# A change to a kernel

A Trainium2 kernel in raw Bass. Each change is traced through the code before it is run; then its result is given, and at the end why.

## The inputs

The reference program's inputs, by name, type and shape:

~~~text
x: float32 [12500, 128]
src: int32 [200000]
dst: int32 [200000]
edge_attr_4: float32 [200000, 4]
edge_attr_64: float32 [200000, 64]
edge_weight: float32 [200000]
node_vec1: float32 [12500, 1]
L0_gnn_W_self: float32 [128, 128]
L0_gnn_b_self: float32 [128]
L0_gnn_W_neigh: float32 [128, 128]
L0_gnn_b_neigh: float32 [128]
L0_gnn_scale: float32 [256]
L0_gnn_offset: float32 [256]
L1_gnn_W_sc0: float32 [32, 32]
L1_gnn_W_sc1: float32 [32, 32]
L1_gnn_W_l1_0: float32 [32, 32]
L1_gnn_W_l1_1: float32 [32, 32]
L1_gnn_W_fc1: float32 [64, 64]
L1_gnn_W_fc2: float32 [64, 128]
L1_gnn_W_l2_A0: float32 [32, 32]
L1_gnn_W_l2_B0: float32 [32, 32]
L1_gnn_W_l2_C1: float32 [32, 32]
L1_gnn_W_l2_D1: float32 [32, 32]
L1_gnn_W_l3_A: float32 [32, 1]
L1_gnn_W_l3_B: float32 [32, 1]
~~~

## The kernel

This version passes the check below. Parts that the changes do not touch are left out, as marked.

~~~python
import concourse.bass as bass
from concourse import mybir
from contextlib import ExitStack
F32 = mybir.dt.float32
I32 = mybir.dt.int32
ALU = mybir.AluOpType
ACT = mybir.ActivationFunctionType
AX = mybir.AxisListType
P = 128
N = 12500
E = 200000
D = 128
MUL = 32
EF = 64
TH = 4
HE = P * TH
TS = 2 * TH
SG = 2 * HE
NSG = -(-E // SG)
NFULL = E // SG
LAST = E - SG
TWICE = NFULL * SG - LAST
NH = 2 * NSG
W = 40
NT = max(N + W + 4, -(-N // 512) * 512)
FAR = 1.0e6
NP = P
CB = 4
BN = NP * CB
NB = -(-N // BN)
NPADB = NB * BN
PLAST = (N - (NB - 1) * BN) // CB
ROUND = 12582912.0
PI = 3.14159250
# ... lines 35 to 40 stand in the diff
HC = 2
HB = NP * HC
NHB = -(-N // HB)
HLAST = (N - (NHB - 1) * HB) // HC
def sweep(eng, body, first, last, lo, hi, ring=UN):
    for s in range(first, lo):
        body(s, s // ring, s % ring)
    with eng.Fori(lo // ring, hi // ring) as q:
        for j in range(ring):
            body(q * ring + j, q, j)
    for s in range(hi, last):
        body(s, s // ring, s % ring)
def at(s, q, j, back, ring=UN):
    return s - back, q + (j - back) // ring, (j - back) % ring
def settle(eng, mark):
    eng.sem_inc(mark, 1)
def done(eng, signal, step, back=0):
    if not isinstance(step, int) or step >= back:
        eng.wait_ge(signal, step - back + 1)
def uses(eng, signal, rnd, each):
    if not isinstance(rnd, int) or rnd > 0:
        eng.wait_ge(signal, rnd * each)
def refine(dve, v, r0, t, r, steps, m):
    dve.scalar_tensor_tensor(out=t[:, 0, :], in0=r0, scalar=-0.5, in1=v, op0=ALU.mult, op1=ALU.mult).then_inc(steps, 1)
    dve.wait_ge(steps, m * 3 + 1)
    dve.tensor_tensor(t[:, 1, :], t[:, 0, :], r0, ALU.mult).then_inc(steps, 1)
    dve.wait_ge(steps, m * 3 + 2)
    dve.scalar_tensor_tensor(out=r, in0=t[:, 1, :], scalar=1.5, in1=r0, op0=ALU.add, op1=ALU.mult).then_inc(steps, 1)
    dve.wait_ge(steps, m * 3 + 3)
def graph_layers(nc, a, out):
    with ExitStack() as ctx:
        def sb(name, shape, dt=F32):
            return ctx.enter_context(nc.sbuf_tensor(name, shape, dt))
        def sem(name):
            return ctx.enter_context(nc.semaphore(name))
        def bank(name, shape, scope):
            return scope.enter_context(nc.psum_tensor(name, shape, F32))
# ... lines 78 to 84 stand in the diff
        dstf = sb("dstf", [P, NH, TH])
        base0 = sb("base0", [P, NH])
        base = sb("base", [P, NH])
        base_i = sb("base_i", [1, NH], I32)
        lower = sb("lower", [P, P])
        spare = sb("spare", [P, 1])
        npass_i = sb("npass_i", [1, 1], I32)
        iota_f = sb("iota_f", [P, P])
        ident = sb("ident", [P, P])
        ones = sb("ones", [P, P])
        self_wT = sb("self_wT", [P, D])
        neigh_wT = sb("neigh_wT", [P, D])
        node_w = sb("node_w", [P, 2 * D])
        fc1_w = sb("fc1_w", [P, 2 * EF])
        fc2_w = sb("fc2_w", [P, 2 * D])
        lin_w = sb("lin_w", [P, 5, D])
        bias4 = sb("bias4", [1, 2, CB, D])
        vecs = sb("vecs", [P, 4, D])
        attr = sb("attr", [NP, NB * CB])
        attr_s = sb("attr_s", [NP, NB * CB])
        ZPART = NPAD * D // P // ZSPLIT
        assert ZPART * ZSPLIT * P == NPAD * D
        early = ctx.enter_context(ExitStack())
        offs = early.enter_context(nc.sbuf_tensor("offs_s", [P, D], F32))
        zeros = early.enter_context(nc.sbuf_tensor("zeros", [P, ZPART], F32))
        dst0 = early.enter_context(nc.sbuf_tensor("dst0", [P, NH, TH], F32))
        near0 = early.enter_context(nc.sbuf_tensor("near0", [P, NH], F32))
        near_i = early.enter_context(nc.sbuf_tensor("near_i", [1, NH], I32))
# ... lines 113 to 119 stand in the diff
            w_nat = tmp("w_nat", [P, 2, D])
            sc_f = tmp("sc_f", [P, D])
            lin_f = tmp("lin_f", [P, 4, D])
            ang_f = tmp("ang_f", [P, 1])
# ... lines 124 to 132 stand in the diff
            span1 = tmp("span1", [98, 1])
            tot = tmp("tot", [1, 4])
# ... lines 135 to 159 stand in the diff
                    sp.dma_start(rows[:, 2:4, :], a["L0_gnn_offset"].rearrange("(o b d) -> o b d", o=1, b=2)).then_inc(wts_in, 16)
                    sp.dma_start(brow[:, 0, :], a["L0_gnn_b_self"].rearrange("(o d) -> o d", o=1)).then_inc(wts_in, 16)
                    sp.dma_start(brow[:, 1, :], a["L0_gnn_b_neigh"].rearrange("(o d) -> o d", o=1)).then_inc(wts_in, 16)
                    sp.wait_ge(attr_z, 1)
                    sp.dma_start(attr_r[0:NB - 1, :, :].rearrange("b p c -> b (p c)"),
                                 a["node_vec1"][0:(NB - 1) * BN].rearrange("(b n) o -> b (n o)", b=NB - 1)).then_inc(wts_in, 16)
                    sp.dma_start(attr_r[NB - 1:NB, 0:PLAST, :].rearrange("b p c -> b (p c)"),
                                 a["node_vec1"][(NB - 1) * BN:N].rearrange("(b n) o -> b (n o)", b=1)).then_inc(wts_in, 16)
                @block.scalar
                def _(act):
                    act.wait_ge(zeroed, 5)
                    n = 0
                    def put(to, fro):
                        nonlocal n
                        act.dma_start(to, fro).then_inc(blk_in, 16)
                        n += 16
                    for r in range(2):
                        put(fc1_w[EF * r:EF * (r + 1), EF * r:EF * (r + 1)], a["L1_gnn_W_fc1"])
                        put(fc2_w[EF * r:EF * (r + 1), D * r:D * (r + 1)], a["L1_gnn_W_fc2"])
                    put(node_w[0:MUL, D:D + MUL], a["L1_gnn_W_l1_0"])
                    put(sc_f[0:MUL, 0:MUL], a["L1_gnn_W_sc0"])
                    put(lin_f[0:MUL, 0, 0:MUL], a["L1_gnn_W_l2_A0"])
                    put(ang_f[0:MUL, 0:1], a["L1_gnn_W_l3_A"])
                    for d in range(3):
                        c = MUL * (d + 1)
                        put(node_w[MUL + d:D:3, D + c:D + c + MUL], a["L1_gnn_W_l1_1"])
                        put(sc_f[MUL + d:D:3, c:c + MUL], a["L1_gnn_W_sc1"])
                        put(lin_f[c:c + MUL, 0, c:c + MUL], a["L1_gnn_W_l2_D1"])
                        put(lin_f[0:MUL, d + 1, c:c + MUL], a["L1_gnn_W_l2_C1"])
                        put(lin_f[c:c + MUL, d + 1, 0:MUL], a["L1_gnn_W_l2_B0"])
# ... lines 190 to 199 stand in the diff
                    pool.memset(zeros[:, :], 0.0).then_inc(z_set, 1)
                    pool.memset(fc1_w[:, :], 0.0).then_inc(zeroed, 1)
                    pool.memset(fc2_w[:, :], 0.0).then_inc(zeroed, 1)
                    pool.memset(node_w[:, :], 0.0).then_inc(zeroed, 1)
                    pool.memset(sc_f[:, :], 0.0).then_inc(zeroed, 1)
                    pool.memset(ident[:, :], 0.0).then_inc(idn, 1)
                    pool.iota(iota_i[:, :], pattern=[[1, P]], base=0, channel_multiplier=0).then_inc(idn, 1)
                    pool.iota(part_i[:, :], pattern=[[1, 1]], base=0, channel_multiplier=1).then_inc(idn, 1)
                    pool.memset(ones[:, :], 1.0).then_inc(idn, 1)
                    pool.wait_ge(idn, 1)
                    pool.affine_select(out=ident[:, :], in_=ident[:, :], compare_op=ALU.not_equal, fill=1.0,
                                       base=0, pattern=[[-1, P]], channel_multiplier=1).then_inc(idf, 1)
                @block.vector
                def _(dve):
                    step = 0
                    def link(ins):
                        nonlocal step
# ... lines 217 to 254 stand in the diff
                    dve.tensor_copy(base_i[:, :], base0[0:1, :])
# ... lines 256 to 261 stand in the diff
                    dve.tensor_tensor(offs[:, :], vecs[:, 2, :], vecs[:, 3, :], ALU.add)
                    link(dve.tensor_copy(attr[:, :].rearrange("p (b c) -> p c b", c=CB), ps_at[:, :, :]))
                    dve.tensor_scalar(attr_s[:, :], attr[:, :], float(MUL) ** -0.5, None, ALU.mult)
                    dve.wait_ge(blk_in, 16 * 26)
                    for d in range(3):
                        c = MUL * (d + 1)
                        dve.tensor_scalar(lin_f[c:c + MUL, d + 1, 0:MUL], lin_f[c:c + MUL, d + 1, 0:MUL],
                                          3.0 ** -0.5, None, ALU.mult)
                        dve.tensor_scalar(ang_f[c:c + MUL, 0:1], ang_f[c:c + MUL, 0:1],
                                          3.0 ** -0.5, None, ALU.mult)
                    dve.tensor_scalar(fc1_w[:, :], fc1_w[:, :], 1.0 / 8.0, None, ALU.mult)
                    link(dve.tensor_scalar(fc2_w[:, :], fc2_w[:, :], 1.0 / 8.0, None, ALU.mult))
                    dve.tensor_copy(node_w[:, 0:MUL], sc_f[:, 0:MUL])
                    dve.tensor_copy(node_w[:, MUL:D].rearrange("p (w d) -> p d w", d=3),
                                    sc_f[:, MUL:D].rearrange("p (d w) -> p d w", d=3))
                    dve.tensor_copy(lin_w[:, 4, :], ang_f[:, 0:1].to_broadcast([P, D]))
                    dve.tensor_copy(lin_w[:, 0:4, 0:MUL], lin_f[:, :, 0:MUL])
                    dve.tensor_copy(lin_w[:, 0:4, MUL:D].rearrange("p k (w d) -> p k d w", d=3),
                                    lin_f[:, :, MUL:D].rearrange("p k (d w) -> p k d w", d=3))
                @block.tensor
# ... lines 282 to 302 stand in the diff
        def used(b):
            return PLAST if isinstance(b, int) and b == NB - 1 else NP
        def flat(tile):
            return tile.rearrange("p c d -> p (c d)")
        def live(b):
            return not isinstance(b, int) or 0 <= b < NB
        def first_edge(eng, s):
            return min(s * SG, LAST) if isinstance(s, int) else eng.snap(s * SG)
        def edges_of(t, e0, tail):
            v = t[bass.ds(e0, SG)]
            return v.rearrange("(h p k) -> p h k", h=2, p=P) if not tail else \
                v.rearrange("(h p k) e -> p h (k e)", h=2, p=P)
        def live_sg(s):
            return not isinstance(s, int) or 0 <= s < NSG
        def live_self(b):
            return not isinstance(b, int) or 0 <= b < NHB
        assert NHB * UN == NSG
        with ExitStack() as s2:
            def tmp(name, shape, dt=F32):
                return s2.enter_context(nc.sbuf_tensor(name, shape, dt))
            def sem(name):
                return s2.enter_context(nc.semaphore(name))
            src_s = tmp("src_s", [P, UN, TS], I32)
            srow_s = tmp("srow_s", [P, UN, SG], I32)
# ... lines 327 to 329 left out
            rel = tmp("rel0", [P, 2, TH])
# ... lines 331 to 335 left out
            to_i = tmp("to_i", [P, UN, TS], I32)
            near = tmp("near", [W, 2, TS, P])
            vals = tmp("vals", [P, UN, TS, D])
            past = tmp("past", [P, NH, TH])
# ... lines 340 to 356 left out
            ps_self = bank("ps_self", [P, 2, HC, P], s2)
            ps_n = [bank(f"ps_n{i}", [W, TH, P], s2) for i in range(2)]
            ps_v = [bank(f"ps_v{i}", [P, TH, D], s2) for i in range(2)]
            ps_t = bank("ps_et", [P, TS // 2, P], s2)
            ps_h = [bank(f"ps_eh{i}", [P, TS // 2, P], s2) for i in range(2)]
            ld = [sem(f"n_ld{i}") for i in range(UN)]
            xw_ld = [sem(f"n_xw_ld{i}") for i in range(UN)]
            added = [sem(f"n_added{i}") for i in range(NTAB)]
# ... lines 365 to 376 left out
            sems0 = [x_ld, res_st, s_tr, s_xT, s_mm, s_relu, s_stat, s_var, s_keep, s_cen, s_hn, s_add, s_sd, s_rs, s_nw, s_res] + ld + xw_ld + added + e64_ld + hid_st + [e_tr, e_eT, e_fc1, e_sig, e_hid] + [n_srcf, n_rel, n_hot, n_same, n_before, n_away, n_away2, n_to, n_psn, n_near,
                                          n_psv, n_vals, n_scat, n_bases]
            PER = TS // NTAB
            npass = nc.values_load(npass_i[0:1, 0:1], min_val=1, max_val=N // W + 1)
            with nc.Fori(0, npass):
                with nc.Block() as block:
                    @block.sync
                    def _(sp):
                        def loads(s, q, j):
# ... lines 386 to 389 left out
                            settle(sp, passed)
                            done(sp, n_psv, s, UN)
                            settle(sp, passed)
                            sp.dma_start(src_s[:, j, :].rearrange("p (h k) -> p h k", h=2),
                                         edges_of(a["src"], e0, False)).then_inc(ld[j], 16)
                            sp.dma_start(srow_s[:, j, :],
                                         a["src"][bass.ds(e0, SG)].rearrange("(o e) -> o e", o=1).to_broadcast([P, SG])).then_inc(ld[j], 16)
# ... lines 397 to 405 left out
                        def self_used(b):
                            return HLAST if isinstance(b, int) and b == NHB - 1 else NP
# ... lines 408 to 424 left out
                        sweep(sp, body, 0, NSG + 2 * UN, 8, 192)
                        for i in range(UN):
                            sp.wait_ge(hid_st[i], 16 * len(range(i, NSG, UN)))
                        sp.wait_ge(res_st, 16 * NHB)
                    @block.vector
                    def _(dve):
                        def self_statistics(b):
# ... lines 432 to 436 left out
                            settle(dve, passed)
# ... lines 438 to 442 left out
                        def self_result(b):
# ... lines 444 to 447 left out
                            for c in range(HC):
                                last = dve.tensor_scalar(hn[:, c, :], h[:, c, :], mv[:, c, 0:1], rs[:, c:c + 1],
                                                         ALU.subtract, ALU.mult)
                            last.then_inc(s_cen, 1)
                            done(dve, s_cen, b)
                            dve.tensor_tensor(hn[:, :, :], hn[:, :, :], vecs[0:NP, 0, None, :].to_broadcast([NP, HC, D]),
                                              ALU.mult).then_inc(s_hn, 1)
# ... lines 455 to 459 left out
                            dve.tensor_tensor(res[:, :, :], hn[:, :, :], offs[:, None, :].to_broadcast([NP, HC, D]),
# ... lines 461 to 468 left out
                        def edge_part(s, q, j):
                            k = j % 2
                            rows = srow_s[:, j, :].rearrange("p (h e k) -> p h k e", h=2, k=TH)
# ... lines 472 to 475 left out
                            dve.tensor_tensor(rel[:, :, :], dst0[:, bass.ds(s * 2, 2), :],
                                              near0[:, bass.ds(s * 2, 2), None].to_broadcast([P, 2, TH]),
                                              ALU.subtract).then_inc(n_rel, 1)
                            done(dve, n_srcf, s)
                            done(dve, n_psn, s, 2)
                            for t in range(TS):
                                last = dve.tensor_scalar(same[:, k, t, :], rows[:, t // TH, t % TH, :], srcf[:, t:t + 1], None,
# ... lines 483 to 485 left out
                            for t in range(TS):
                                last = dve.tensor_scalar(hot[:, k, t, :], iota_f[:, 0:W],
                                                         rel[:, t // TH, t % TH:t % TH + 1], ew_s[:, j, t:t + 1],
                                                         ALU.is_equal, ALU.mult)
# ... lines 490 to 492 left out
                            for t in range(TS):
                                last = dve.scalar_tensor_tensor(out=junk[:, t, :], in0=rows[:, t // TH, t % TH, :],
                                                                scalar=srcf[:, t:t + 1], in1=lower[:, :],
                                                                op0=ALU.is_equal, op1=ALU.mult,
                                                                accum_out=before[:, t:t + 1])
                            last.then_inc(n_before, 1)
                            dve.tensor_scalar(away[:, 0, :], srcf[:, :], -1.0, spare[:, 0:1], ALU.mult, ALU.add).then_inc(n_away, 1)
                            done(dve, n_before, s)
                            done(dve, n_away, s)
                            dve.scalar_tensor_tensor(out=away[:, 1, :], in0=before[:, :], scalar=1.0, in1=away[:, 0, :],
                                                     op0=ALU.min, op1=ALU.mult).then_inc(n_away2, 1)
# ... lines 504 to 508 left out
                            dve.scalar_tensor_tensor(out=hid[:, j, :, :], in0=sig[:, k, :, :], scalar=1.679,
                                                     in1=ps_h[k][:, :, :], op0=ALU.mult, op1=ALU.mult).then_inc(e_hid, 1)
                        sweep(dve, body, 0, NSG + 3, 4, 192)
                        dve.tensor_scalar(base[:, :], base[:, :], float(W), None, ALU.add).then_inc(n_bases, 1)
                        dve.wait_ge(n_bases, 1)
                        dve.tensor_tensor(past[:, :, :], dst0[:, :, :], base[:, :, None].to_broadcast([P, NH, TH]),
                                          ALU.is_lt).then_inc(n_bases, 1)
                        dve.tensor_scalar(near0[:, :], base[:, :], float(N - W), None, ALU.min).then_inc(n_bases, 1)
                        dve.wait_ge(n_bases, 3)
                        dve.scalar_tensor_tensor(out=dst0[:, :, :], in0=past[:, :, :], scalar=FAR, in1=dst0[:, :, :],
                                                 op0=ALU.mult, op1=ALU.add).then_inc(n_bases, 1)
# ... lines 520 to 522 left out
                    def _(pe):
                        def body(s, q, j):
                            if live_sg(s):
# ... lines 526 to 528 left out
                                for t in range(TS // 2):
                                    last = pe.transpose(ps_t[:, t, :], e64_s[:, j, 2 * t:2 * t + 2, :].rearrange("p t e -> p (t e)"),
                                                        ident[:, :])
# ... lines 532 to 535 left out
                                for t in range(TS):
                                    last = pe.matmul(ps_n[t // TH][:, t % TH, :], hot[:, k, t, :], same[:, k, t, :],
# ... lines 538 to 543 left out
                            if live_sg(m):
# ... lines 545 to 548 left out
                                for t in range(TS):
                                    last = pe.matmul(ps_v[t // TH][:, t % TH, :], near[:, k, t, :], xw_s[:, i, t // TH, :],
                                                     start=True, stop=True)
                                last.then_inc(n_psv, 1)
                            if j == 3 and live_self(q):
                                uses(pe, x_ld, q + 1, 16)
                                done(pe, s_xT, q, 1)
                                for c in range(HC):
                                    last = pe.transpose(ps_self[:, 0, c, 0:NP], x_in[:, c, :], ident[0:NP, 0:NP])
                                last.then_inc(s_tr, 1)
                            if j == 0 and live_self(q - 1):
                                done(pe, s_xT, q - 1)
                                done(pe, s_relu, q - 1, 1)
                                pe.matmul(ps_self[0:NP, 1, :, :], ones[0:1, 0:NP], bias4[:, 0, 0:HC, :], start=True, stop=False,
# ... lines 563 to 567 left out
                        sweep(pe, body, 0, NSG + 1, 4, 192)
                    @block.scalar
                    def _(act):
                        def body(s, q, j):
                            if live_sg(s):
# ... lines 573 to 578 left out
                                act.copy(near[:, k, 0:TH, :], ps_n[0][:, :, :])
                                act.copy(near[:, k, TH:TS, :], ps_n[1][:, :, :]).then_inc(n_near, 1)
# ... lines 581 to 584 left out
                            if live_sg(m):
# ... lines 586 to 588 left out
                                act.copy(vals[:, i, 0:TH, :], ps_v[0][:, :, :])
                                act.copy(vals[:, i, TH:TS, :], ps_v[1][:, :, :]).then_inc(n_vals, 1)
                            if j == 3 and live_self(q):
                                uses(act, x_ld, q + 1, 16)
                                done(act, s_add, q, 1)
                                act.copy(x_keep[:, :, :], x_in[:, :, :]).then_inc(s_keep, 1)
                                done(act, s_tr, q)
                                done(act, s_mm, q, 1)
                                act.copy(xT[:, :, :], ps_self[:, 0, :, 0:NP]).then_inc(s_xT, 1)
                            if j == 0 and live_self(q - 1):
                                done(act, s_mm, q - 1)
                                done(act, s_cen, q - 1, 1)
                                act.activation(h[:, :, :], ps_self[0:NP, 1, :, :], ACT.Relu).then_inc(s_relu, 1)
                            if j == 1 and live_self(q - 1):
                                done(act, s_var, q - 1)
                                done(act, s_rs, q - 1, 1)
                                act.activation(sd[:, :], var[:, :], ACT.Sqrt).then_inc(s_sd, 1)
# ... lines 606 to 626 stand in the diff
                nc.all_engine_barrier(sems_to_clear=range(nums[0], nums[0] + len(nums)))
        early.close()
        table = sb("table", [P, 2, NT])
        with ExitStack() as s3:
            def tmp(name, shape, dt=F32):
                return s3.enter_context(nc.sbuf_tensor(name, shape, dt))
            b_in = tmp("b_in", [NP, UN, CB, D])
            t_in = tmp("t_in", [NP, TR, CB, D])
            blank = tmp("blank", [P, 2 * NT // NB])
            nT = tmp("nT", [P, 2, CB, NP])
            h = tmp("h_m", [NP, 2, CB, D])
            y = tmp("y_m", [NP, 2, CB, D])
            pack = tmp("pack", [NP, UN, CB, 2, D])
            f_sb = tmp("f_sb", [NP, UN, CB, D])
            x1T = tmp("x1T", [P, 2, CB, NP])
# ... lines 642 to 648 left out
            ps_m = [bank(f"ps_mm{i}", [NP, CB, D], s3) for i in range(2)]
            ps_n = bank("ps_mn", [P, CB, P], s3)
            ps_t = bank("ps_mt", [P, CB, P], s3)
            ps_f = [bank(f"ps_mf{i}", [NP, CB, 2 * D], s3) for i in range(2)]
# ... lines 653 to 667 left out
            with nc.Block() as block:
                @block.sync
                def _(sp):
# ... lines 671 to 679 left out
                    sweep(sp, body, 0, NB + 5, 16, 24, TR)
                @block.gpsimd
                def _(pool):
                    pool.memset(blank[:, :], 0.0).then_inc(m_blank, 1)
                    def body(b, q, j):
                        for t in range(1, NTAB):
                            m, r, i = at(b, q, j, 2 * t - 1, TR)
                            if live(m):
# ... lines 688 to 691 left out
                                settle(pool, passed)
# ... lines 693 to 696 left out
                        if live(m):
                            done(pool, m_cen, m)
                            done(pool, m_x1, m, 2)
                            pool.tensor_tensor(y[:, i % 2, :, :], h[:, i % 2, :, :],
                                               vecs[0:NP, 1, None, :].to_broadcast([NP, CB, D]), ALU.mult).then_inc(m_hs, 1)
# ... lines 702 to 704 left out
                    sweep(pool, body, 0, NB + 8, 16, 24, TR)
                @block.tensor
                def _(pe):
                    def body(s, q, j):
                        b = s
                        if live(b):
                            uses(pe, t_acc[j], q + 1, 16 * (NTAB - 1))
                            done(pe, m_nT, b, 1)
                            for c in range(CB):
                                last = pe.transpose(ps_n[:, c, :], t_in[:, j, c, :], ident[:, :])
                            last.then_inc(m_sum, 1)
                        b, r, i = at(s, q, j, 1, TR)
                        if live(b):
# ... lines 718 to 720 left out
                            pe.matmul(ps_m[k][:, :, :], ones[0:1, 0:NP], bias4[:, 1, :, :], start=True, stop=False,
# ... lines 722 to 727 left out
                        if live(m):
                            done(pe, m_x1, m)
                            done(pe, m_x1T, m, 1)
                            for c in range(CB):
                                last = pe.transpose(ps_t[:, c, 0:NP], pack[:, i % UN, c, 0, :], ident[0:NP, 0:NP])
# ... lines 733 to 740 left out
                    sweep(pe, body, 0, NB + 5, 8, 24, TR)
                @block.scalar
                def _(act):
# ... lines 744 to 750 left out
                    def body(b, q, j):
                        if live(b):
                            act.copy(clear[:, bass.ds(b * (2 * NT // NB), 2 * NT // NB)], blank[:, :]).then_inc(cleared, 1)
# ... lines 754 to 783 left out
                    sweep(act, body, 0, NB + 6, 8, 24)
                    for i in range(UN):
                        act.wait_ge(pk_st[i], 32 * len(range(i, NB, UN)))
                @block.vector
                def _(dve):
                    def statistics(m, rows, which, eps):
# ... lines 790 to 793 left out
                        settle(dve, passed)
# ... lines 795 to 800 left out
                    def centre(m, rows, to, which):
# ... lines 802 to 805 left out
                        for c in range(CB):
                            last = dve.tensor_scalar(to[:, c, :], rows[:, c, :], mv[:, which, c, 0:1], rs[:, which, c:c + 1],
                                                     ALU.subtract, ALU.mult)
# ... lines 809 to 824 left out
                    sweep(dve, body, 0, NB + 3, 8, 24)
        with ExitStack() as s4:
            def tmp(name, shape, dt=F32):
                return s4.enter_context(nc.sbuf_tensor(name, shape, dt))
            src_s = tmp("src_e", [P, UN, TS], I32)
# ... lines 830 to 832 left out
            rel = tmp("rel1", [P, 2, TH])
# ... lines 834 to 838 left out
            ps_w = [bank(f"ps_ew{i}", [P, TS, 4, MUL], s4) for i in range(2)]
            ps_u = [bank(f"ps_eu{i}", [P, 2, 4, W], s4) for i in range(2)]
            ps_c = [bank(f"ps_ec{i}", [P, 2, 2, W], s4) for i in range(2)]
# ... lines 842 to 851 left out
            with nc.Block() as block:
                @block.vector
                def _(dve):
# ... lines 855 to 857 left out
                    dve.wait_ge(cleared, NB)
            npass = nc.values_load(npass_i[0:1, 0:1], min_val=1, max_val=N // W + 1)
            with nc.Fori(0, npass):
                with nc.Block() as block:
                    @block.sync
                    def _(sp):
                        def body(s, q, j):
                            e0 = first_edge(sp, s)
                            uses(sp, gath[j], q, 16 * TS)
                            settle(sp, passed)
# ... lines 868 to 874 left out
                        sweep(sp, body, 0, NSG, 4, 192)
                    @block.gpsimd
                    def _(pool):
                        def body(s, q, j):
                            uses(pool, src_ld[j], q + 1, 16)
                            done(pool, e_prod, s, UN)
                            settle(pool, passed)
# ... lines 882 to 885 left out
                        sweep(pool, body, 0, NSG, 4, 192)
                        for i in range(UN):
                            pool.wait_ge(gath[i], 16 * TS * len(range(i, NSG, UN)))
                        pool.dma_reset(range(min(x.num for x in gath), max(x.num for x in gath) + 1))
                    @block.tensor
                    def _(pe):
                        def body(s, q, j):
# ... lines 893 to 901 left out
                            if live_sg(m):
# ... lines 903 to 906 left out
                                for t in range(TS):
                                    hf = t // TH
# ... lines 909 to 922 left out
                        sweep(pe, body, 0, NSG + 2, 4, 192)
                    @block.scalar
                    def _(act):
# ... lines 926 to 943 left out
                        sweep(act, body, 0, NSG + 1, 4, 192)
                    @block.vector
                    def _(dve):
                        def body(s, q, j):
                            if live_sg(s):
                                k = j % 2
                                done(dve, e_raw, s, 1)
                                dve.tensor_tensor(rel[:, :, :], dstf[:, bass.ds(s * 2, 2), :],
                                                  base[:, bass.ds(s * 2, 2), None].to_broadcast([P, 2, TH]),
                                                  ALU.subtract).then_inc(e_rel, 1)
                                done(dve, e_rel, s)
                                done(dve, e_hot, s, 2)
                                dve.tensor_tensor(raw[:, k, :, :], iota_f[:, None, 0:W].to_broadcast([P, TS, W]),
                                                  rel[:, :, :].rearrange("p h k -> p (h k)")[:, :, None].to_broadcast([P, TS, W]),
# ... lines 958 to 960 left out
                                for g in range(2):
                                    dve.tensor_tensor(prod[:, k, :, g, 0:MUL], ps_w[k][:, :, g, :], fg[:, j, :, 0:MUL], ALU.mult)
                                    last = dve.tensor_tensor(
                                        prod[:, k, :, g, MUL:D].rearrange("p t (d u) -> p t d u", d=3),
                                        ps_w[k][:, :, 2 + g, None, :].to_broadcast([P, TS, 3, MUL]),
                                        fg[:, j, :, MUL:D].rearrange("p t (d u) -> p t d u", d=3), ALU.mult)
# ... lines 967 to 978 left out
                        sweep(dve, body, 0, NSG + 3, 4, 192)
# ... lines 980 to 984 left out
                assert nums == list(range(nums[0], nums[0] + len(nums)))
                nc.all_engine_barrier(sems_to_clear=range(nums[0], nums[0] + len(nums)))
        with ExitStack() as s5:
            def tmp(name, shape, dt=F32):
                return s5.enter_context(nc.sbuf_tensor(name, shape, dt))
            sin_a = tmp("sin_a", [NP, NB * CB])
            cos_a = tmp("cos_a", [NP, NB * CB])
            ang_r = tmp("ang_r", [NB, NP, CB])
            th = tmp("th", [NP, NB * CB])
            k2 = tmp("k2", [NP, NB * CB])
            r1 = tmp("r1", [NP, 2, NB * CB])
            over = tmp("over", [NP, NB * CB])
            trig = tmp("trig", [NP, 2, NB * CB])
# ... lines 998 to 1009 left out
            ps_a = bank("ps_fa", [NP, CB, NB], s5)
            ps_c = [bank(f"ps_fc{i}", [NP, CB, D], s5) for i in range(2)]
# ... lines 1012 to 1014 left out
            with nc.Block() as block:
                @block.sync
                def _(sp):
# ... lines 1018 to 1021 left out
                    sp.dma_start(ang_r[:, :, :].rearrange("b p c -> b (p c)"), ang_d.rearrange("o (b n) -> (o b) n", b=NB)).then_inc(a_in, 16)
                @block.tensor
                def _(pe):
                    pe.wait_ge(a_in, 16)
                    for c in range(CB):
                        last = pe.transpose(ps_a[:, c, :], ang_r[:, :, c], ident[0:NB, 0:NB])
                    last.then_inc(a_T, 1)
                @block.vector
                def _(dve):
                    step = 0
                    def link(ins):
                        nonlocal step
                        step += 1
                        ins.then_inc(a_step, 1)
                        dve.wait_ge(a_step, step)
                    dve.wait_ge(a_T, 1)
                    link(dve.tensor_scalar(th[:, :].rearrange("p (b c) -> p c b", c=CB), ps_a[:, :, :], 0.1, None, ALU.mult))
                    link(dve.scalar_tensor_tensor(out=th[:, :], in0=th[:, :], scalar=1.0 / 32.0, in1=attr[:, :],
                                                  op0=ALU.mult, op1=ALU.mult))
                    link(dve.tensor_scalar(k2[:, :], th[:, :], 0.15915494309189535, ROUND, ALU.mult, ALU.add))
                    link(dve.tensor_scalar(k2[:, :], k2[:, :], ROUND, None, ALU.subtract))
                    for part in TWO_PI:
                        link(dve.scalar_tensor_tensor(out=th[:, :], in0=k2[:, :], scalar=-part, in1=th[:, :],
                                                      op0=ALU.mult, op1=ALU.add))
                    link(dve.tensor_scalar(r1[:, 0, :], th[:, :], PI, -PI, ALU.min, ALU.max))
                    link(dve.tensor_scalar(th[:, :], th[:, :], 1.5707963267948966, None, ALU.add))
                    link(dve.tensor_scalar(over[:, :], th[:, :], PI, -6.283185307179586, ALU.is_gt, ALU.mult))
                    link(dve.tensor_tensor(th[:, :], th[:, :], over[:, :], ALU.add))
# ... lines 1050 to 1052 left out
                    link(dve.tensor_tensor(sin_a[:, :], trig[:, 0, :], attr[:, :], ALU.mult))
                    link(dve.tensor_scalar(sin_a[:, :], sin_a[:, :], 1.0 / 32.0, None, ALU.mult))
# ... lines 1055 to 1061 left out
            with nc.Block() as block:
                @block.sync
                def _(sp):
# ... lines 1065 to 1067 left out
                    sweep(sp, body, UN, NB, UN, 24)
                @block.tensor
                def _(pe):
                    def body(b, q, j):
                        done(pe, f_y, b, 2)
                        for c in range(CB):
                            last = pe.transpose(ps_c[j % 2][:, c, :], table[:, 0, b * BN + c:(b + 1) * BN:CB], ident[:, :])
                        last.then_inc(f_tr, 1)
                    for b in range(NB):
                        body(b, b // UN, b % UN)
                @block.scalar
                def _(act):
# ... lines 1080 to 1096 left out
                    sweep(act, body, 0, NB + 2, 4, 24)
                    for i in range(UN):
                        act.wait_ge(o_st[i], 16 * len(range(i, NB, UN)))
                @block.vector
                def _(dve):
                    def body(b, q, j):
                        k = j % 2
                        if live(b):
                            uses(dve, xs_ld[j], q + 1, 16)
                            for c in range(CB):
                                last = dve.scalar_tensor_tensor(out=t_sb[:, c, :], in0=xs_in[:, j, c, 1, :],
                                                                scalar=cos_a[:, bass.ds(b * CB + c, 1)], in1=xs_in[:, j, c, 0, :],
                                                                op0=ALU.mult, op1=ALU.add)
# ... lines 1110 to 1113 left out
                            for c in range(CB):
                                last = dve.scalar_tensor_tensor(out=y[:, k, c, :], in0=ps_c[k][:, c, :],
                                                                scalar=sin_a[:, bass.ds(b * CB + c, 1)], in1=t_sb[:, c, :],
                                                                op0=ALU.mult, op1=ALU.add)
# ... lines 1118 to 1123 left out
                        if live(m):
# ... lines 1125 to 1128 left out
                            dve.scalar_tensor_tensor(out=nb[:, i % 2, :], in0=mv[:, i % 2, :, 0], scalar=-1.0,
                                                     in1=rs[:, i % 2, :], op0=ALU.mult, op1=ALU.mult).then_inc(f_nb, 1)
                        if live(b):
                            dve.wait_ge(f_st, b * 2 + 1)
                            settle(dve, passed)
# ... lines 1134 to 1139 left out
                    sweep(dve, body, 0, NB + 1, 4, 24)
_INS = ["x", "src", "dst", "edge_attr_4", "edge_attr_64", "edge_weight", "node_vec1", "L0_gnn_W_self", "L0_gnn_b_self",
# ... lines 1142 to 1157 left out
~~~

## The check

Each version is built for the chip and then run in the instruction-level simulator with its race detector on. The run must end, and the outputs must be finite and agree with the reference within bounds. A version can fail by a data race, a semaphore race, a deadlock, NaN or inf, wrong values, a read of memory that it has not written, or a refusal by the build. The simulator fills memory that was never written with NaN and refuses most reads of bytes that still belong to an earlier tile.

## Change 1, to the kernel above

~~~diff
--- before.py
+++ after.py
@@ -35,6 +35,7 @@
 TWO_PI = (6.28125, 1.9340515136718750e-3, 1.2556635e-6)
 NTAB = 4
 ZSPLIT = 6
+PAIRS = 3
 NPAD = 99 * P
 UN = 4
 TR = 8
@@ -78,7 +79,7 @@
         base_d = nc.dram_tensor("base_scratch", (N, D), F32, kind="Internal").ap()
         f_d = nc.dram_tensor("f_scratch", (NPADB, D), F32, kind="Internal").ap()
         xs_d = nc.dram_tensor("xs_scratch", (NPADB, 2 * D), F32, kind="Internal").ap()
-        passed, cleared, z_st = sem("passed"), sem("cleared"), sem("sums_zeroed")
+        passed, cleared, z_st = sem("passed"), sem("cleared"), [sem(f"sums_zeroed{i}") for i in range(NTAB)]
         sums_d = [nc.dram_tensor(f"sums_scratch{i}", (NPAD, D), F32, kind="Internal").ap() for i in range(NTAB)]
         ang_d = nc.dram_tensor("angle_scratch", (1, NPADB), F32, kind="Internal").ap()
         hid_d = nc.dram_tensor("hid_scratch", (NSG * P, TS // 2 * P), F32, kind="Internal").ap()
@@ -113,7 +114,9 @@
         with ExitStack() as s0:
             def tmp(name, shape, dt=F32):
                 return s0.enter_context(nc.sbuf_tensor(name, shape, dt))
-            dst_i = tmp("dst_i", [P, NH, TH], I32)
+            dst_i = tmp("dst_i", [98, 4, HE], I32)
+            dst_r = tmp("dst_r", [98, 4, HE])
+            own = tmp("own", [98, HE])
             iota_i = tmp("iota_i", [P, P], I32)
             part_i = tmp("part_i", [P, 1], I32)
             part_f = tmp("part_f", [P, 1])
@@ -124,9 +127,6 @@
             rows = tmp("rows", [1, 4, D])
             brow = tmp("brow", [1, 2, D])
             attr_r = tmp("attr_r", [NB, NP, CB])
-            lo_p = tmp("lo_p", [P, NH])
-            hi_p = tmp("hi_p", [P, NH])
-            last_m = tmp("last_m", [P, 2, TH])
             ext = tmp("ext", [98, 2, 4])
             diag = tmp("diag", [98, 4, 98])
             span = tmp("span", [98, 4])
@@ -135,25 +135,25 @@
             base_c = tmp("base_c", [1, NH])
             ps_w = bank("ps_w", [P, 2, D], s0)
             ps_at = bank("ps_at", [NP, CB, NB], s0)
-            ps_lo = bank("ps_lo", [98, 4, P], s0)
-            ps_hi = bank("ps_hi", [98, 4, P], s0)
-            ps_b = bank("ps_b", [P, NH], s0)
+            ps_bs = bank("ps_bs", [P, NH + 98], s0)
+            ps_b, ps_s = ps_bs[:, 0:NH], ps_bs[0:1, NH:NH + 98]
+            ps_d = [bank(f"ps_d{i}", [P, 4, 98], s0) for i in range(TH)]
             ps_v = bank("ps_v", [P, 4, D], s0)
-            ps_s = bank("ps_s", [1, 98], s0)
             zeroed, idn, idf, attr_z, z_set = sem("zeroed"), sem("idn"), sem("idf"), sem("attr_zeroed"), sem("zeros_set")
             dst_in, dst2_in, wts_in, blk_in = sem("dst_in"), sem("dst2_in"), sem("wts_in"), sem("blk_in")
-            ext_p, ext_t, ext_d, diag_d, bc_d = sem("ext_p"), sem("ext_t"), sem("ext_d"), sem("diag_d"), sem("bc_d")
+            far_set, rows_f, rows_t, diag_d, bc_d = sem("far_set"), sem("rows_f"), sem("rows_t"), sem("diag_d"), sem("bc_d")
             span_d, span_t = sem("span_d"), sem("span_t")
             wT_d, step0 = sem("wT_d"), sem("step0")
             NCH = NH // 98
-            assert NH == 98 * 4
+            assert NH == 98 * 4 and 2 * NFULL == 3 * 98 + 96 and HE <= TWICE < SG
             with nc.Block() as block:
                 @block.sync
                 def _(sp):
-                    full = a["dst"][0:NFULL * SG].rearrange("(s h p k) -> p (s h) k", h=2, p=P, k=TH)
-                    sp.dma_start(dst_i[:, 0:2 * NFULL, :], full).then_inc(dst_in, 16)
-                    sp.dma_start(dst_i[:, 2 * NFULL:NH, :],
-                                 a["dst"][LAST:E].rearrange("(h p k) -> p h k", h=2, p=P)).then_inc(dst2_in, 16)
+                    sp.dma_start(dst_i[:, 0:3, :], a["dst"][0:3 * 98 * HE].rearrange("(g r e) -> r g e", g=3, r=98)).then_inc(dst_in, 16)
+                    sp.wait_ge(far_set, 1)
+                    sp.dma_start(dst_i[0:96, 3, :], a["dst"][3 * 98 * HE:NFULL * SG].rearrange("(r e) -> r e", r=96)).then_inc(dst2_in, 16)
+                    sp.dma_start(dst_i[97:98, 3, TWICE - HE:HE],
+                                 a["dst"][NFULL * SG:E].rearrange("(o e) -> o e", o=1)).then_inc(dst2_in, 16)
                     sp.dma_start(w_nat[:, 0, :], a["L0_gnn_W_self"]).then_inc(wts_in, 16)
                     sp.dma_start(w_nat[:, 1, :], a["L0_gnn_W_neigh"]).then_inc(wts_in, 16)
                     sp.dma_start(rows[:, 0:2, :], a["L0_gnn_scale"].rearrange("(o b d) -> o b d", o=1, b=2)).then_inc(wts_in, 16)
@@ -190,10 +190,10 @@
                         put(ang_f[c:c + MUL, 0:1], a["L1_gnn_W_l3_B"])
                     assert n == 16 * 26
                     act.wait_ge(z_set, 1)
-                    for z in range(ZSPLIT):
-                        for i in range(NTAB):
+                    for i in range(NTAB):
+                        for z in range(ZSPLIT):
                             act.dma_start(sums_d[i].rearrange("(p r) d -> p (r d)", p=P)[:, z * ZPART:(z + 1) * ZPART],
-                                          zeros[:, :]).then_inc(z_st, 16)
+                                          zeros[:, :]).then_inc(z_st[i], 16)
                 @block.gpsimd
                 def _(pool):
                     pool.memset(attr_r[:, :, :], 0.0).then_inc(attr_z, 1)
@@ -217,38 +217,38 @@
                         step += 1
                         ins.then_inc(step0, 1)
                         dve.wait_ge(step0, step)
+                    dve.memset(dst_i[:, 3, :], int(FAR)).then_inc(far_set, 1)
                     dve.memset(lin_f[:, :, :], 0.0).then_inc(zeroed, 1)
-                    dve.wait_ge(dst2_in, 16)
                     dve.wait_ge(dst_in, 16)
-                    link(dve.tensor_copy(dstf[:, :, :], dst_i[:, :, :]))
-                    t0 = TWICE // HE
-                    link(dve.memset(dstf[:, 2 * NFULL:2 * NFULL + t0, :], FAR))
-                    link(dve.memset(dstf[0:(TWICE - t0 * HE) // TH, 2 * NFULL + t0, :], FAR))
-                    dve.tensor_reduce(lo_p[:, :], dstf[:, :, :], AX.X, ALU.min)
-                    link(dve.tensor_scalar(last_m[:, :, :], dstf[:, 2 * NFULL:NH, :], FAR, None, ALU.is_lt))
-                    link(dve.tensor_tensor(last_m[:, :, :], last_m[:, :, :], dstf[:, 2 * NFULL:NH, :], ALU.mult))
-                    dve.tensor_reduce(hi_p[:, 0:2 * NFULL], dstf[:, 0:2 * NFULL, :], AX.X, ALU.max)
-                    dve.tensor_reduce(hi_p[:, 2 * NFULL:NH], last_m[:, :, :], AX.X, ALU.max).then_inc(ext_p, 1)
+                    dve.tensor_copy(dst_r[:, 0:3, :], dst_i[:, 0:3, :]).then_inc(rows_f, 1)
+                    dve.wait_ge(dst2_in, 32)
+                    dve.tensor_copy(dst_r[:, 3, :], dst_i[:, 3, :]).then_inc(rows_f, 1)
+                    dve.wait_ge(rows_f, 2)
+                    dve.tensor_reduce(ext[:, 0, :], dst_r[:, :, :], AX.X, ALU.min)
+                    dve.tensor_reduce(ext[:, 1, 0:3], dst_r[:, 0:3, :], AX.X, ALU.max)
+                    link(dve.scalar_tensor_tensor(out=own[:, :], in0=dst_r[:, 3, :], scalar=FAR, in1=dst_r[:, 3, :],
+                                                  op0=ALU.is_lt, op1=ALU.mult))
+                    link(dve.tensor_reduce(ext[:, 1, 3:4], own[:, :], AX.X, ALU.max))
+                    link(dve.tensor_tensor(span[:, :], ext[:, 1, :], ext[:, 0, :], ALU.subtract))
+                    dve.wait_ge(idf, 1)
+                    dve.tensor_tensor(diag[:, :, :], ident[0:98, None, 0:98].to_broadcast([98, 4, 98]),
+                                      ext[:, 0, :, None].to_broadcast([98, 4, 98]), ALU.mult).then_inc(diag_d, 1)
+                    dve.tensor_reduce(span1[:, :], span[:, :], AX.X, ALU.max).then_inc(span_d, 1)
                     dve.wait_ge(idn, 4)
                     dve.tensor_copy(iota_f[:, :], iota_i[:, :])
                     link(dve.tensor_copy(part_f[:, :], part_i[:, :]))
                     dve.tensor_scalar(lower[:, :], iota_f[:, :], part_f[:, 0:1], None, ALU.is_lt)
                     dve.tensor_scalar(spare[:, :], part_f[:, :], float(N), None, ALU.add)
-                    dve.tensor_copy(dst0[:, :, :], dstf[:, :, :])
-                    dve.wait_ge(ext_t, 1)
-                    dve.tensor_reduce(ext[:, 0, :], ps_lo[:, :, :], AX.X, ALU.min)
-                    link(dve.tensor_reduce(ext[:, 1, :], ps_hi[:, :, :], AX.X, ALU.max))
-                    link(dve.tensor_tensor(span[:, :], ext[:, 1, :], ext[:, 0, :], ALU.subtract))
-                    dve.tensor_tensor(diag[:, :, :], ident[0:98, None, 0:98].to_broadcast([98, 4, 98]),
-                                      ext[:, 0, :, None].to_broadcast([98, 4, 98]), ALU.mult).then_inc(diag_d, 1)
-                    link(dve.tensor_reduce(span1[:, :], span[:, :], AX.X, ALU.max))
-                    dve.wait_ge(wts_in, 16 * 8)
-                    dve.tensor_copy(bias4[:, :, :, :], brow[:, :, None, :].to_broadcast([1, 2, CB, D])).then_inc(span_d, 1)
                     dve.wait_ge(span_t, 1)
                     link(dve.tensor_reduce(tot[:, 0:1], ps_s[:, :], AX.X, ALU.max))
                     link(dve.tensor_scalar(tot[:, 1:2], tot[:, 0:1], 1.0 / W, 0.5 + 0.25 / W, ALU.mult, ALU.add))
                     link(dve.tensor_scalar(tot[:, 2:3], tot[:, 1:2], ROUND, ROUND, ALU.add, ALU.subtract))
                     dve.tensor_copy(npass_i[:, :], tot[:, 2:3])
+                    dve.wait_ge(rows_t, 1)
+                    for k in range(TH):
+                        last = dve.tensor_copy(dstf[:, :, k], ps_d[k][:, :, :].rearrange("p g r -> p (g r)"))
+                    link(last)
+                    dve.tensor_copy(dst0[:, :, :], dstf[:, :, :])
                     dve.wait_ge(bc_d, 1)
                     link(dve.tensor_scalar(base0[:, :], ps_b[:, :], float(N), None, ALU.min))
                     dve.tensor_copy(base[:, :], base0[:, :])
@@ -256,6 +256,7 @@
                     link(dve.tensor_scalar(near0[:, :], base0[:, :], float(N - W), None, ALU.min))
                     dve.tensor_copy(near_i[:, :], near0[0:1, :])
                     dve.wait_ge(wT_d, 1)
+                    dve.tensor_copy(bias4[:, :, :, :], brow[:, :, None, :].to_broadcast([1, 2, CB, D]))
                     dve.tensor_copy(self_wT[:, :], ps_w[:, 0, :])
                     dve.tensor_copy(neigh_wT[:, :], ps_w[:, 1, :])
                     link(dve.tensor_copy(vecs[:, :, :], ps_v[:, :, :]))
@@ -282,21 +283,21 @@
                 def _(pe):
                     pe.wait_ge(idf, 1)
                     pe.wait_ge(idn, 4)
+                    pe.wait_ge(rows_f, 2)
+                    for k in range(TH):
+                        for g in range(4):
+                            last = pe.transpose(ps_d[k][:, g, :], dst_r[:, g, k:HE:TH], ident[0:98, 0:98])
+                    last.then_inc(rows_t, 1)
+                    pe.wait_ge(diag_d, 1)
+                    pe.matmul(ps_b[:, :], ones[0:98, :], diag[:, :, :], start=True, stop=True).then_inc(bc_d, 1)
+                    pe.wait_ge(span_d, 1)
+                    pe.transpose(ps_s[:, :], span1[:, :], ident[0:98, 0:98]).then_inc(span_t, 1)
                     pe.wait_ge(wts_in, 16 * 8)
                     for r in range(2):
                         pe.transpose(ps_w[:, r, :], w_nat[:, r, :], ident[:, :])
                     for c in range(CB):
                         pe.transpose(ps_at[:, c, :], attr_r[:, :, c], ident[0:NB, 0:NB])
                     pe.matmul(ps_v[:, :, :], ones[0:1, :], rows[:, :, :], start=True, stop=True).then_inc(wT_d, 1)
-                    pe.wait_ge(ext_p, 1)
-                    for c in range(4):
-                        pe.transpose(ps_lo[:, c, :], lo_p[:, 98 * c:98 * (c + 1)], ident[:, :])
-                        last = pe.transpose(ps_hi[:, c, :], hi_p[:, 98 * c:98 * (c + 1)], ident[:, :])
-                    last.then_inc(ext_t, 1)
-                    pe.wait_ge(diag_d, 1)
-                    pe.matmul(ps_b[:, :], ones[0:98, :], diag[:, :, :], start=True, stop=True).then_inc(bc_d, 1)
-                    pe.wait_ge(span_d, 1)
-                    pe.transpose(ps_s[:, :], span1[:, :], ident[0:98, 0:98]).then_inc(span_t, 1)
         def rows_of(t, b):
             n = used(b) * CB if t.shape[0] < NPADB else BN
             return t[bass.ds(b * BN, n), :].rearrange("(p c) d -> p (c d)", c=CB)
@@ -606,21 +607,28 @@
                         sweep(act, body, 0, NSG + 2, 4, 192)
                     @block.gpsimd
                     def _(pool):
-                        pool.wait_ge(z_st, 16 * NTAB * ZSPLIT)
+                        def adds_so_far(i, s, t):
+                            if isinstance(s, int) and s < PAIRS:
+                                return s * 2 * PER + t // 2
+                            return (PAIRS * 2 * PER if i < 2 else 0) + (s - PAIRS) * PER + t // NTAB
                         def body(s, q, j):
                             done(pool, n_to, s)
                             done(pool, n_vals, s)
+                            pair = isinstance(s, int) and s < PAIRS
                             for t in range(TS):
-                                i = t % NTAB
-                                if not isinstance(s, int) or s * PER + t // NTAB > 0:
-                                    pool.wait_ge(added[i], s * (16 * PER) + 16 * (t // NTAB))
+                                i = t % 2 if pair else t % NTAB
+                                if isinstance(s, int) and s in (0, PAIRS) and t < NTAB:
+                                    pool.wait_ge(z_st[i], 16 * ZSPLIT)
+                                n = adds_so_far(i, s, t)
+                                if not isinstance(n, int) or n > 0:
+                                    pool.wait_ge(added[i], n * 16)
                                 settle(pool, n_scat if t == TS - 1 else passed)
                                 pool.indirect_dma_start(
                                     out=sums_d[i], out_offset=bass.IndirectOffsetOnAxis(ap=to_i[:, j, t:t + 1], axis=0),
                                     in_=vals[:, j, t, :], in_offset=None, compute_op=ALU.add).then_inc(added[i], 16)
                         sweep(pool, body, 0, NSG, 4, 192)
                         for i in range(NTAB):
-                            pool.wait_ge(added[i], 16 * PER * NSG)
+                            pool.wait_ge(added[i], 16 * adds_so_far(i, NSG, 0))
                         pool.dma_reset(range(min(x.num for x in added), max(x.num for x in added) + 1))
                 nums = sorted(x.num for x in sems0)
                 assert nums == list(range(nums[0], nums[0] + len(nums)))
~~~

### Trace

1. The diff, in order.
 - PAIRS = 3 is added, and z_st becomes four semaphores.
 - dst_i becomes [98, 4, 512] I32. dst_r and own are new; lo_p, hi_p and last_m go.
 - PSUM: ps_lo, ps_hi, ps_b and ps_s go. ps_bs (with views ps_b and ps_s) and ps_d[0..3] come.
 - Semaphores: ext_p, ext_t and ext_d go; far_set, rows_f and rows_t come.
 - SP loads dst in three DMAs. ACT zeroes table by table.
 - The DVE preamble is rebuilt, and the bias4 copy moves behind wT_d. PE order changes.
 - Pool scatter: tables 0 and 1 alone for s < 3, then four tables, with adds_so_far as the count.

2. Constants. NSG = 196, NFULL = 195, LAST = 198976, TWICE = 199680 - 198976 = 704, NH = 392. The assert gives 2*195 = 390 = 294 + 96 and 512 <= 704 < 1024, so it holds.

3. Do the rows of dst_i cover every half? DMA one reads 0:150528 as (g r e), so half 98g + r sits at [r, g, :]. DMA two reads 150528:199680, which is 49152 = 96*512 elements, into rows 0..95 of g = 3. DMA three reads 199680:200000, 320 elements, into row 97 columns 192:512, also 320. Row 96 and row 97 columns 0:192 keep the memset of 1000000. The removed code made half 390 wholly FAR and the first 704 - 512 = 192 elements of half 391 FAR. The contents are the same and no byte is left unwritten.

4. Is the memset ordered against DMAs two and three? "sp.wait_ge(far_set, 1)" stands before both; DMA one touches only g = 0..2. DVE reads g = 3 after dst2_in reaches 32, the full sum of two DMAs, so no partial count can satisfy it. That wait also follows far_set, so DVE's own memset has completed. Closed.

5. DVE reads after writes, which the Trainium skill's VectorE page says need a semaphore on one engine. dst_r is followed by rows_f >= 2. Both ext reductions precede the linked own instruction. The reduction of own is linked, then span is linked. diag reads ext and ident, with "dve.wait_ge(idf, 1)" before it. span1 reads the linked span. Each has a later completion wait in between.

6. Values. For half 390 the min is 1e6 and own is 0, so span is -1e6 and base0 becomes min(1e6, N) = 12500, as with last_m before. For half 391, own drops the FAR entries and keeps the 320 real ones. Index zero as a product is harmless to a max.

7. Transposes. dst_r[:, g, k:512:4] is [98, 128]; out ps_d[k][:, g, :] is [128, 98] with ident [98, 98]. Element e = 4p + k lands at dstf[p, 98g + r, k], the former layout (s h p k). All four k are copied from PSUM after rows_t, the last is linked, then dst0 is copied. Operands start at partition 0 and are fp32 in PSUM.

8. PSUM space by bank: ps_w 1, ps_at 1, ps_bs 490*4 = 1960 bytes 1, ps_d four of 1568 bytes 4, ps_v 1: eight of eight. The next phase also uses eight, so nothing outer holds a bank.

9. Do ps_b and ps_s in one bank conflict? PE writes ps_b (bc_d), waits for span_d, then writes ps_s (span_t). The second write may clear bits but not data, as the PSUM page of the Trainium skill states, and nothing accumulates there. DVE first touches the bank after span_t, so both PE writes are over; it reads ps_b later still. PE then writes only ps_w, ps_at and ps_v, while DVE reads ps_bs and ps_d. No shared bank is touched at once.

10. Is there a cycle? DVE reaches span_d needing only DMAs, idf and its own steps. SP needs far_set, DVE's first instruction, and attr_z from Pool. PE needs idf, idn 4, rows_f 2, diag_d and span_d, all of which DVE and Pool give before DVE waits on PE. PE then waits for wts_in at 128, eight DMAs: two w_nat, two rows, two brow, two attr_r. No cycle.

11. Removed waits. DVE no longer waits on wts_in. It reads brow only after wT_d, whose matmul follows PE's wait for 128. dst2_in and dst_in are waited on in the new positions. Npass still uses tot after span_t.

12. SBUF growth in s0: 8192 + 8192 + 2048 against 6272 + 3136 + 32, about 9 KB. The preamble tiles printed total below 100 KB, so space is ample.

13. Scatter counts, PER = 2. s = 0: t = 0..7 on tables 0, 1 with n = 0, 0, 1, 1, 2, 2, 3, 3. s = 2, t = 7: n = 8 + 3 = 11 on table 1, matching four adds per group. s = 3: tables 0 and 1 at 12, tables 2 and 3 at 0; at t = 4..7 the counts are 13, 13, 1, 1. Loop s = 4: table 0 has 12 + 2 = 14, table 2 has 2. End: 12 + 193*2 = 398 and 386; 2*398 + 2*386 = 1568 = 196*8. The final waits are reachable and exact.

14. Is each table zeroed first? s = 0, t < 4 waits z_st[0] and z_st[1] at 96 = 16*6; s = 3, t = 0..3 waits on all four, each before the scatter into its own table. Both s are Python ints, since the prologue is 0..3. z_st is outside sems0, so later passes find it still at 96. zeros is released by early.close() after those waits.

15. Are vals and to_i slots reused too early? The consumers' waits are left out. Pool signals n_scat before t = 7. Formerly that meant all of s - 1 and t = 0..3 of s had landed. In pair mode t = 6 and 7 prove t = 0..5 of s as well, and t = 0, 1 prove s - 1. At s = 3 counts of 12 prove all pair adds. The signal promises at least as much as before. A left-out consumer reading added[] directly would be off, but no printed line shows one.

16. Dynamic n is 12 + (s - 3)*2 + t//4, times 16: affine in s. It puts an int on the left of an addition; the printed lines do not show whether that form is supported, and nothing suggests refusal.

17. Forecast. No fault is found. The riskiest new access is the scatter-add into tables 2 and 3, closed by "pool.wait_ge(z_st[i], 16 * ZSPLIT)" at s = 3 and the counts of adds_so_far. Next is the shared bank ps_bs, closed by span_t. The version should pass.

Verdict before the run: it passes the check (chance of passing: 86 in 100).

### Result

The version passed the check. It also gave the right result on a Trainium2 chip.

## Why change 1 passed

A near version failed with a data race:

~~~text
PsumBankConflict: PSUM bank conflict (core 0): DVE READ(ps_x) and the earlier PE WRITE(ps_x) both use PSUM bank 1, partitions 0-31, and nothing orders them: the earlier instruction is PE instruction #24 and engine DVE is only synchronized with PE instructions through #18.
Prior Instruction I-240 :  PE Matmult out=[dt.float32@ps_x_set+75:[[198, 128], [1, 25]]] in=[dt.float32@ident_set:[[128, 25], [1, 25]], dt.float32@attr_r_set+3:[[512, 25], [4, 128]]] start_tensor_calc=True stop_tensor_calc=True is_transpose=True tile_size=(32, 128) tile_position=(0, 0) 
[cut]
~~~

From that version to this one:

~~~diff
--- before.py
+++ after.py
@@ -135,9 +135,8 @@
             base_c = tmp("base_c", [1, NH])
             ps_w = bank("ps_w", [P, 2, D], s0)
-            ps_x = bank("ps_x", [P, CB * NB + 98], s0)
-            ps_at = ps_x[:, 0:CB * NB].rearrange("p (c b) -> p c b", c=CB)
-            ps_s = ps_x[0:1, CB * NB:CB * NB + 98]
+            ps_at = bank("ps_at", [NP, CB, NB], s0)
+            ps_bs = bank("ps_bs", [P, NH + 98], s0)
+            ps_b, ps_s = ps_bs[:, 0:NH], ps_bs[0:1, NH:NH + 98]
             ps_d = [bank(f"ps_d{i}", [P, 4, 98], s0) for i in range(TH)]
-            ps_b = bank("ps_b", [P, NH], s0)
             ps_v = bank("ps_v", [P, 4, D], s0)
             zeroed, idn, idf, attr_z, z_set = sem("zeroed"), sem("idn"), sem("idf"), sem("attr_zeroed"), sem("zeros_set")
~~~

The fragile place is the packing of `ps_s` into a shared PSUM bank, because PE now runs its weight work after the span transpose. Here `ps_b` and `ps_s` share `ps_bs`. PE writes both before `.then_inc(span_t, 1)`, and DVE first reads the bank after `dve.wait_ge(span_t, 1)`. PE's later writes in this block go to `ps_w`, `ps_at` and `ps_v`, all other banks.

In the near version `ps_s` shared `ps_x` with `ps_at`. PE order gives 16 transposes into `ps_d`, the `ps_b` matmul (17) and the `ps_s` transpose (18, `span_t`). Then come two `ps_w` transposes (19, 20) and four `ps_at` transposes (21 to 24). The message names `PE instruction #24`, reading `attr_r_set+3` and writing `ps_x_set+75`, which is c = 3. DVE was synchronized only `through #18`. The DVE read is likely `dve.tensor_reduce(tot[:, 0:1], ps_s[:, :], AX.X, ALU.max)`; its columns are disjoint from those #24 writes.

The deciding rule is that a PE write and a DVE access to one bank and quadrant must be ordered, whatever the bytes. The message applies it, and the Trainium skill's PSUM page says such a collision raises a hardware error. The near version on a chip is not run.

The trace in hindsight. The forecast was right. Step 9 decided it: both PE writes to `ps_bs` precede DVE's first touch, and the later PE writes use other banks. One step is loose: step 16 gives the dynamic n as 12 + (s - 3)*2 + t//4, but the 12 holds for tables 0 and 1 only and is 0 for tables 2 and 3, as step 13 counts it. The verdict does not rest on it. Step 17 ranked this bank second, behind the zeroing of tables 2 and 3, though the near run shows the bank packing is what breaks. Step 15 rested partly on left-out consumers of `n_scat`, and step 16 guessed that the builder accepts an int added on the left. The pass settles both for this version.

To carry over. When PE work is reordered or small PSUM tiles are packed into one bank, list every PE write to that bank issued after the semaphore the reader waits on, even where the columns are disjoint.
